# Softmax sums and the residual rows move from SBUF into PSUM in a cross-attention kernel, with the matching waits and small statistics buffers reworked

A Trainium2 kernel in raw Bass, reviewed for correctness before it was run.

## The reference

~~~python
import numpy as np
import jax
import jax.numpy as jnp
def _softmax(x, axis=-1):
    return jax.nn.softmax(x, axis=axis)
def _gelu(x):
    return jax.nn.gelu(x, approximate=True)
def _silu(x):
    return jax.nn.silu(x)
def _sigmoid(x):
    return jax.nn.sigmoid(x)
def _layernorm(x, axis=-1, eps=1e-05):
    m = jnp.mean(x, axis=axis, keepdims=True)
    v = jnp.var(x, axis=axis, keepdims=True)
    return (x - m) / jnp.sqrt(v + eps)
def _scatter_add(tgt, idx, src, axis=0):
    return tgt.at[idx].add(src)
def _segment_sum(src, seg, n):
    return jax.ops.segment_sum(src, seg, n)
kernel_name = 'mk_xattn_seq_d1_seqx_r2_5eebc4'
def setup_inputs(seed: int=0):
    np.random.seed(seed)
    _w = jnp.asarray
    def _rec_inputs():
        import jax
        import jax.numpy as jnp
        _rk = jax.random.key(seed)
        x = -0.0009896 + 1 * jax.random.normal(jax.random.fold_in(_rk, 1), (2, 2048, 512), jnp.float32)
        _lenS = 2048 - jax.random.randint(jax.random.fold_in(_rk, 7), (2,), 0, max(1, 2048 // 4) + 1, jnp.int32)
        _lenS2 = 77 - jax.random.randint(jax.random.fold_in(_rk, 8), (2,), 0, max(1, 77 // 4) + 1, jnp.int32)
        _ctx_768P = jax.random.normal(jax.random.fold_in(_rk, 11), (2, 16, 384), jnp.float32)
        _ctx_768c = jax.random.dirichlet(jax.random.fold_in(_rk, 511), 0.3 * jnp.ones((16,), jnp.float32), (2, 77))
        _ctx_768t = jnp.einsum('bsk,bkd->bsd', _ctx_768c, _ctx_768P)
        _ctx_768t = _ctx_768t * jax.lax.rsqrt(jnp.mean(jnp.square(_ctx_768t)) + 1e-12) * 0.953939
        ctx_768 = 0.00095986 + 0.999812 * (_ctx_768t + 0.3 * jax.random.normal(jax.random.fold_in(_rk, 611), (2, 77, 384), jnp.float32))
        _validS = jnp.arange(2048)[None, :] < _lenS[:, None]
        _validS2 = jnp.arange(77)[None, :] < _lenS2[:, None]
        _causal = jnp.tril(jnp.ones((2048, 2048), dtype=bool))
        mask_BxS2_if1 = jnp.where(jnp.ones((2, 77), dtype=bool), 1, 0).astype(jnp.int32)
        return (x, ctx_768, mask_BxS2_if1)
    x, ctx_768, mask_BxS2_if1 = _rec_inputs()
    def _L0_xattn_setup():
        import jax, jax.numpy as jnp
        import numpy as np
        import math
        H = 8
        D = 512
        D_I = 512
        D_L = 384
        EPS = 1e-05
        key = jax.random.key(seed)
        ks = jax.random.split(key, 8)
        B, NQ, NK = (8, 196, 128)
        img_embed = jax.random.normal(ks[0], (B, NQ, D_I), dtype=jnp.float32)
        sent_embed = jax.random.normal(ks[1], (B, NK, D_L), dtype=jnp.float32)
        atten_mask = jnp.ones((B, NK), dtype=jnp.int32)
        Wq = jax.random.normal(ks[2], (D_I, H * D), dtype=jnp.float32) * (1.0 / math.sqrt(D_I))
        Wk = jax.random.normal(ks[3], (D_L, H * D), dtype=jnp.float32) * (1.0 / math.sqrt(D_L))
        Wv = jax.random.normal(ks[4], (D_L, H * D), dtype=jnp.float32) * (1.0 / math.sqrt(D_L))
        Wo = jax.random.normal(ks[5], (H * D, D_I), dtype=jnp.float32) * (1.0 / math.sqrt(H * D))
        gamma = jnp.ones((D_I,), dtype=jnp.float32)
        beta = jnp.zeros((D_I,), dtype=jnp.float32)
        return {'img_embed': img_embed, 'sent_embed': sent_embed, 'atten_mask': atten_mask, 'Wq': Wq, 'Wk': Wk, 'Wv': Wv, 'Wo': Wo, 'gamma': gamma, 'beta': beta}
    _L0_xattn_all = _L0_xattn_setup()
    _L0_xattn_in = {k: v for k, v in _L0_xattn_all.items() if k in ('Wq', 'Wk', 'Wv', 'Wo', 'gamma', 'beta')}
    del _L0_xattn_all
    return {'x': x, 'ctx_768': ctx_768, 'mask_BxS2_if1': mask_BxS2_if1, 'L0_xattn_Wq': _L0_xattn_in['Wq'], 'L0_xattn_Wk': _L0_xattn_in['Wk'], 'L0_xattn_Wv': _L0_xattn_in['Wv'], 'L0_xattn_Wo': _L0_xattn_in['Wo'], 'L0_xattn_gamma': _L0_xattn_in['gamma'], 'L0_xattn_beta': _L0_xattn_in['beta']}
def reference(x, ctx_768, mask_BxS2_if1, L0_xattn_Wq, L0_xattn_Wk, L0_xattn_Wv, L0_xattn_Wo, L0_xattn_gamma, L0_xattn_beta):
    import jax
    import jax.numpy as jnp
    def _L0_xattn_ref(img_embed, sent_embed, atten_mask, Wq, Wk, Wv, Wo, gamma, beta):
        import jax, jax.numpy as jnp
        import numpy as np
        import math
        H = 8
        D = 512
        D_I = 512
        D_L = 384
        EPS = 1e-05
        B = img_embed.shape[0]
        Q = (img_embed @ Wq).reshape(B, -1, H, D).transpose(0, 2, 1, 3)
        K = (sent_embed @ Wk).reshape(B, -1, H, D).transpose(0, 2, 1, 3)
        V = (sent_embed @ Wv).reshape(B, -1, H, D).transpose(0, 2, 1, 3)
        score = jnp.einsum('bhqd,bhkd->bhqk', Q, K) / math.sqrt(D)
        mask = (atten_mask != 0)[:, None, None, :]
        score = jnp.where(mask, score, -jnp.inf)
        attn = jax.nn.softmax(score, axis=-1)
        ctx = jnp.einsum('bhqk,bhkd->bqhd', attn, V).reshape(B, -1, H * D)
        out = ctx @ Wo + img_embed
        mu = jnp.mean(out, axis=-1, keepdims=True)
        var = jnp.var(out, axis=-1, keepdims=True)
        return (out - mu) * jax.lax.rsqrt(var + EPS) * gamma + beta
    x = _L0_xattn_ref(x, ctx_768, mask_BxS2_if1, L0_xattn_Wq, L0_xattn_Wk, L0_xattn_Wv, L0_xattn_Wo, L0_xattn_gamma, L0_xattn_beta)
    return x
_drawn_inputs = setup_inputs
def setup_inputs(seed=0):
    import zlib
    import numpy as np
    out = dict(_drawn_inputs(seed))
    spreads = {'L0_xattn_gamma': (1.0, 0.2), 'L0_xattn_beta': (0.0, 0.1)}
    factors = {}
    for name, (base, spread) in spreads.items():
        noise = np.random.default_rng([zlib.crc32(name.encode()), seed]).standard_normal(out[name].shape)
        drawn = base * np.exp(spread * noise) if base else spread * noise
        out[name] = jnp.asarray(drawn.astype(out[name].dtype))
    for name, factor in factors.items():
        out[name] = (out[name] * factor).astype(out[name].dtype)
    return out
~~~

## The kernel before

This version passed the check below.

Parts that the change does not touch are left out, as marked.

~~~python
from contextlib import ExitStack
import concourse.bass as bass
from concourse import mybir
F32 = mybir.dt.float32
F32R = mybir.dt.float32r
I32 = mybir.dt.int32
ALU = mybir.AluOpType
ACT = mybir.ActivationFunctionType
AX_X = mybir.AxisListType.X
P = 128
BANK = 512
EPS = 1e-5
DMA_INC = 16
HALF_LOWEST = -3.0e38
PAD_FROM = 96
class Shapes:
    def __init__(self, x_tiles, ctx_t, w_proj, w_out, mask):
        self.tiles = x_tiles.shape[0]
        self.model_t = x_tiles.shape[2]
        self.model = self.model_t * P
        self.ctx_t = ctx_t.shape[1]
        self.toks = ctx_t.shape[2]
        self.batches, self.keys = mask.shape
        self.heads = w_proj.shape[0]
        self.dim = w_proj.shape[2] * P
        self.dim_t = self.dim // P
        self.row = self.heads * self.keys
        self.half = self.row // 2
        self.key_t = -(-self.row // P)
        self.per_batch = self.tiles // self.batches
        assert self.toks == self.batches * self.keys and self.half <= BANK and self.heads % 2 == 0
        assert 2 * self.toks <= BANK and self.model <= BANK and self.dim_t == self.model_t == 4
        assert self.batches == 2
    def key_rows(self, j):
        return min(P, self.row - j * P)
def transposes_during(s):
    plan, j = [], 0
    for h in range(s.heads + 1):
        ready = []
        while j < s.key_t and j * P + s.key_rows(j) <= s.keys * h:
            ready += [(j, b) for b in range(s.batches)]
            j += 1
        plan.append(ready)
    return plan
def build(nc, x_tiles, x_rows, ctx_t, wk, wq_t, wv, wo, mask, gamma, beta, out):
    s = Shapes(x_tiles, ctx_t, wk, wo, mask)
    T, H, USES = s.tiles, s.heads, 2 * s.heads
    W_RING, XT_RING, X_RING, XS_RING, OUT_RING = 3, 2, 3, 3, 3
    CHUNK = 2
    CHUNKS = T // CHUNK
    WARM_UP = 7
    FULL_PROJ, FULL_OUT = 2, 1
    plan = transposes_during(s)
    groups = [g for part in plan for g in part]
    group_no = {g: n for n, g in enumerate(groups)}
    with ExitStack() as stack:
        def sb(name, shape, dt=F32):
            return stack.enter_context(nc.sbuf_tensor(name, shape, dt))
        def sem(name):
            return stack.enter_context(nc.semaphore(name))
        ctx_sb = sb("ctx_sb", [P, s.ctx_t, s.toks])
        ctx_split = sb("ctx_split", [P, s.ctx_t, 2 * s.toks], F32R)
        identity = sb("identity", [P, P])
        gamma_sb = sb("gamma_sb", [P, s.model])
        beta_sb = sb("beta_sb", [P, s.model])
        mask_sb = sb("mask_sb", [P, s.toks], I32)
        mask_low = sb("mask_low", [P, s.toks])
        mask_bias = sb("mask_bias", [P, s.batches, s.row])
        minus_half = sb("minus_half", [P, 1])
        zeros = sb("zeros", [P, s.model], mybir.dt.bfloat16)
        with ExitStack() as raw:
            w_proj_sb = [raw.enter_context(nc.sbuf_tensor(f"w_proj{n}", [P, s.dim_t, s.ctx_t, P], F32))
                         for n in range(W_RING)]
            w_out_sb = [raw.enter_context(nc.sbuf_tensor(f"w_out{n}", [P, s.model_t, s.dim_t, P], F32))
                        for n in range(W_RING)]
        w_proj_lo = [sb(f"w_proj_lo{n}", [P, s.dim_t, s.ctx_t, P], F32R) for n in range(W_RING)]
        w_out_lo = [sb(f"w_out_lo{n}", [P, s.model_t, s.dim_t, P], F32R) for n in range(W_RING)]
        kv_t = [sb(f"kv_t{n}", [P, s.dim_t, 2 * s.toks], F32R) for n in range(2)]
        rest = [sb(f"rest{n}", [P, 2, s.toks]) for n in range(2)]
        w_out_hi1 = sb("w_out_hi1", [P, s.model_t, s.dim_t, P], F32R)
        a_hi = sb("a_hi", [P, s.model_t, s.batches, s.row], F32R)
        a_lo = sb("a_lo", [P, s.model_t, s.batches, s.row], F32R)
        vw_hi = sb("vw_hi", [P, s.batches, s.key_t, s.model], F32R)
        vw_lo = sb("vw_lo", [P, s.batches, s.key_t, s.model], F32R)
        xt_in = [sb(f"xt_in{n}", [P, CHUNK, s.model]) for n in range(XT_RING)]
        with ExitStack() as early:
            w_proj_hi = [early.enter_context(nc.sbuf_tensor(f"w_proj_hi{n}", [P, s.dim_t, s.ctx_t, P], F32R))
                         for n in range(2)]
        x_in = [sb(f"x_in{n}", [P, CHUNK, s.model]) for n in range(X_RING)]
        assert X_RING * CHUNK * s.model == 2 * s.ctx_t * s.dim
        xt_hi = [sb(f"xt_hi{n}", [P, s.model_t, P], F32R) for n in range(XS_RING)]
        xt_lo = [sb(f"xt_lo{n}", [P, s.model_t, P], F32R) for n in range(XS_RING)]
        prob1 = sb("prob1", [P, s.row])
        neg_max = [sb(f"neg_max{n}", [P, H]) for n in range(2)]
        sums = [sb(f"sums{n}", [P, H]) for n in range(2)]
        inv_sums = sb("inv_sums", [P, H])
        stats = sb("stats", [P, 1, 6])
        mean_var = [sb(f"mean_var{n}", [P, 2]) for n in range(2)]
        var_eps0 = sb("var_eps0", [P, 1])
        rstd0 = sb("rstd0", [P, 1])
        with nc.sbuf_tensor("w_out_hi0", [P, s.model_t, s.dim_t, P], F32R) as w_out_hi0, \
                nc.sbuf_tensor("vw_t", [P, s.model_t, s.batches, s.row], F32) as vw_t:
            w_out_hi = [w_out_hi0, w_out_hi1]
        masked = [sb(f"masked{n}", [P, s.row]) for n in range(2)]
        prob = [sb("prob0", [P, s.row]), prob1]
        assert s.dim_t * s.toks == s.row
        kv_full = prob1[:, :].rearrange("p (m k) -> p m k", m=s.dim_t)
        assert 3 * s.row <= s.dim_t * s.model
        pt_hi = [sb(f"pt_hi{n}", [P, s.key_t, P], F32R) for n in range(2)]
        pt_lo = [sb(f"pt_lo{n}", [P, s.key_t, P], F32R) for n in range(2)]
        resid = sb("resid", [P, s.model])
        centred = [sb(f"centred{n}", [P, s.model]) for n in range(2)]
        out_sb = [sb(f"out_sb{n}", [P, s.model]) for n in range(OUT_RING)]
        var_eps = [var_eps0, sb("var_eps1", [P, 1])]
        rstd = [rstd0, sb("rstd1", [P, 1])]
        stats_last = sb("stats_last", [P, 2, 6])
        pairs = [stack.enter_context(nc.psum_tensor(f"pair{n}", [P, 2, 512], F32)) for n in range(4)]
        ps_scores = pairs[1::-1]
        ps_pt = pairs[2]
        pt_blocks = ps_pt[:, :, :].rearrange("p a n -> p (a n)")[:, 0:s.key_t * P]\
            .rearrange("p (j q) -> p j q", q=P)
        ps_out = pairs[3]
        ps_proj = pairs[0:2]
        ps_outp = pairs[2:4]
        def ps_vw(h, b):
            return (ps_proj if h < H else ps_outp)[1][:, b, :]
        ld_ctx, ld_mask, ld_gamma, ld_beta = sem("ld_ctx"), sem("ld_mask"), sem("ld_gamma"), sem("ld_beta")
        ld_first = [sem(f"ld_first{n}") for n in range(s.dim_t)]
        ld_second = [sem(f"ld_second{n}") for n in range(s.dim_t)]
        ld_third = [sem(f"ld_third{n}") for n in range(2)]
        ld_w_proj = [sem(f"ld_w_proj{n}") for n in range(W_RING)]
        ld_w_out = [sem(f"ld_w_out{n}") for n in range(W_RING)]
        ld_xt = [sem(f"ld_xt{n}") for n in range(XT_RING)]
        ld_x = [sem(f"ld_x{n}") for n in range(X_RING)]
        stored = [sem(f"stored{n}") for n in range(OUT_RING)]
        stored_last = sem("stored_last")
        pe_proj, pe_outp, pe_vw = sem("pe_proj"), sem("pe_outp"), sem("pe_vw")
        pe_scores, pe_pt, pe_out = sem("pe_scores"), sem("pe_pt"), sem("pe_out")
        pe_last = sem("pe_last")
        act_ctx_hi, act_p_hi, act_o_hi = sem("act_ctx_hi"), sem("act_p_hi"), sem("act_o_hi")
        act_kv_hi, act_a_hi, act_vw_t, act_vw_hi = sem("act_kv_hi"), sem("act_a_hi"), sem("act_vw_t"), sem("act_vw_hi")
        act_xt_hi, act_exp, act_pt_hi = sem("act_xt_hi"), sem("act_exp"), sem("act_pt_hi")
        act_scaled = sem("act_scaled")
        dve_mask, dve_ctx_lo, dve_o_lo = sem("dve_mask"), sem("dve_ctx_lo"), sem("dve_o_lo")
        dve_kv_lo, dve_rest = sem("dve_kv_lo"), sem("dve_rest")
        dve_a_lo, dve_vw_t, dve_vw_lo = sem("dve_a_lo"), sem("dve_vw_t"), sem("dve_vw_lo")
        dve_masked, dve_max, dve_inv, dve_prob = sem("dve_masked"), sem("dve_max"), sem("dve_inv"), sem("dve_prob")
        dve_pt_lo, dve_resid, dve_stats, dve_mv = sem("dve_pt_lo"), sem("dve_resid"), sem("dve_stats"), sem("dve_mv")
        dve_ve, dve_p_lo = sem("dve_ve"), sem("dve_p_lo")
        dve_centred, dve_zero, dve_pad, dve_last = sem("dve_centred"), sem("dve_zero"), sem("dve_pad"), sem("dve_last")
        pool_const, pool_p_lo, pool_xt_lo = sem("pool_const"), sem("pool_p_lo"), sem("pool_xt_lo")
        pool_rstd, pool_out = sem("pool_rstd"), sem("pool_out")
        LAST = T - 1
        COLS = s.model // 2
        def last_cols(half):
            return ps_out[:, LAST % 2, 0:COLS] if half == 0 else ps_scores[(LAST - 1) % 2][:, 0, 0:COLS]
        def use(n, ring):
            return DMA_INC * (n // ring + 1)
        def first(pair):
            return pair[:, :, 0:s.toks]
        def second(pair):
            return pair[:, :, s.toks:2 * s.toks]
        def by_batch(ap):
            return ap.rearrange("p m (b k) -> p m b k", b=s.batches)
        def head_cols(t, half, h):
            return t[:, 2 * half:2 * half + 2, :, h * s.keys:(h + 1) * s.keys]
        def tile_cols(w, m):
            return w[:, m, :, :]
        def half_cols(w, half):
            return w[:, 2 * half:2 * half + 2, :, :]
        kv_scale = [float(s.dim) ** -0.5] * H + [1.0] * H
        block = stack.enter_context(nc.Block())
        @block.sync
        def _(sp):
# ... lines 175 to 182 left out
            def load_x(c):
                if c >= X_RING:
                    sp.wait_ge(dve_resid, CHUNK * (c - X_RING + 1))
                sp.dma_start(x_in[c % X_RING][:, :, :], x_v[:, CHUNK * c:CHUNK * (c + 1), :])\
                  .then_inc(ld_x[c % X_RING], DMA_INC)
# ... lines 188 to 224 left out
            for i in range(T + OUT_RING):
                if i % CHUNK == 0 and XT_RING + i // CHUNK < CHUNKS:
                    load_xt(XT_RING + i // CHUNK)
                if i % CHUNK == 0 and i >= 2 * CHUNK and X_RING <= i // CHUNK + 1 < CHUNKS:
                    load_x(i // CHUNK + 1)
                t = i - OUT_RING
                if t == LAST:
                    sp.wait_ge(dve_last, 1)
                    sp.dma_start(out[t * P:(t + 1) * P, 0:COLS], out_sb[t % OUT_RING][:, 0:COLS])\
# ... lines 234 to 242 left out
        def _(pe):
            def short_product(pair, bank, w_hi, w_lo, moving, m, tiles):
                steps = [(w, n, k) for k in range(tiles) for w, n in ((w_hi, 2 * s.toks), (w_lo, s.toks))]
                steps[-2:] = steps[:-3:-1]
                for at, (w, n, k) in enumerate(steps):
                    mm = pe.matmul(pair[:, bank, 0:n], w[:, m, k, :], moving[:, k, 0:n],
                                   start=(at == 0), stop=(at == len(steps) - 1))
                return mm
            def full_product(pair, bank, w, moving, m, tiles):
                for k in range(tiles):
                    mm = pe.matmul(pair[:, bank, 0:s.toks], w[:, m, k, :], moving[:, k, 0:s.toks],
                                   start=(k == 0), stop=(k == tiles - 1))
                return mm
            def wait_kv(u, half):
                if u < FULL_OUT:
# ... lines 258 to 260 left out
            def project_full(u):
                for m in range(s.dim_t):
                    half = m // 2
                    pe.wait_ge((ld_first, ld_second)[u][m], DMA_INC)
                    if m % 2 == 0 and u > 0:
                        wait_kv(u - 1, half)
                    mm = full_product(ps_proj[half], m % 2, w_proj_sb[u], ctx_sb, m, s.ctx_t)
                    if m % 2:
                        mm.then_inc(pe_proj, 1)
            def project(u):
                for m in range(s.dim_t):
                    half = m // 2
                    if m % 2 == 0:
# ... lines 274 to 278 left out
                        wait_kv(u - 1, half)
                    if m == 2 and u > H + 1:
                        pe.wait_ge(dve_vw_lo, sum(len(part) for part in plan[:u - 1 - H]))
                    mm = short_product(ps_proj[half], m % 2, w_proj_hi[u % 2], w_proj_lo[u % W_RING],
# ... lines 283 to 294 left out
            def out_product(u):
                wait_kv(u, 1)
                for m in range(s.model_t):
# ... lines 298 to 307 left out
                    if m % 2:
                        mm.then_inc(pe_outp, 1)
                    if m == 1 and u >= H:
                        transpose_vw(u - H)
            def transpose_vw(h):
                for j, b in plan[h]:
                    n, rows = group_no[j, b], s.key_rows(j)
                    pe.wait_ge(dve_vw_t, 2 * h)
                    if n >= 2:
                        pe.wait_ge(dve_vw_lo, n - 1)
                    if h < H - 1:
                        wait_kv(H + h + 1, 1)
                    elif h == H - 1:
                        pe.wait_ge(dve_masked, 1)
                    for m in range(s.model_t):
                        mm = pe.transpose(ps_vw(h, b)[0:rows, m * P:(m + 1) * P],
                                          vw_t[:, m, b, j * P:j * P + rows], identity[:, :])
                    mm.then_inc(pe_vw, 1)
            def scores(i):
                b = i // s.per_batch
                pe.wait_ge(act_xt_hi, i + 1)
                pe.wait_ge(pool_xt_lo, i + 1)
                if i >= 2:
                    pe.wait_ge(dve_masked, i - 1)
                hi, lo = xt_hi[i % XS_RING], xt_lo[i % XS_RING]
                passes = [(hi, a_hi), (hi, a_lo), (lo, a_hi)]
                for k in range(s.model_t):
                    for n, (xs, a) in enumerate(passes):
                        for half in range(2):
                            mm = pe.matmul(ps_scores[i % 2][:, half, 0:s.half], xs[:, k, :],
                                           a[:, k, b, half * s.half:(half + 1) * s.half],
                                           start=(k == 0 and n == 0),
                                           stop=(k == s.model_t - 1 and n == len(passes) - 1))
                mm.then_inc(pe_scores, 1)
            def transpose_prob(i):
                pe.wait_ge(dve_prob, i + 1)
                if i >= 1:
                    pe.wait_ge(dve_pt_lo, i)
                for j in range(s.key_t):
                    rows = s.key_rows(j)
                    mm = pe.transpose(ps_pt[0:rows, j // 4, (j % 4) * P:(j % 4 + 1) * P],
                                      prob[i % 2][:, j * P:j * P + rows], identity[:, :])
                mm.then_inc(pe_pt, 1)
            def out_rows(i):
                b = i // s.per_batch
                pe.wait_ge(dve_pt_lo, i + 1)
                if i >= 2:
                    pe.wait_ge(dve_resid, i - 1)
                hi, lo = pt_hi[i % 2], pt_lo[i % 2]
                passes = [(hi, vw_hi), (hi, vw_lo), (lo, vw_hi)]
                for j in range(s.key_t):
                    for n, (ps, v) in enumerate(passes):
                        mm = pe.matmul(ps_out[:, i % 2, 0:s.model], ps[:, j, :], v[:, b, j, :],
                                       start=(j == 0 and n == 0),
                                       stop=(j == s.key_t - 1 and n == len(passes) - 1))
                mm.then_inc(pe_out, 1)
            def last_out_rows():
                b = LAST // s.per_batch
                pe.wait_ge(dve_pt_lo, LAST + 1)
                pe.wait_ge(dve_resid, LAST - 1)
                pe.wait_ge(dve_masked, LAST)
                hi, lo = pt_hi[LAST % 2], pt_lo[LAST % 2]
                passes = [(hi, vw_hi), (hi, vw_lo), (lo, vw_hi)]
                for half in range(2):
                    cols = slice(half * COLS, (half + 1) * COLS)
                    for j in range(s.key_t):
                        for n, (ps, v) in enumerate(passes):
                            mm = pe.matmul(last_cols(half), ps[:, j, :], v[:, b, j, cols],
                                           start=(j == 0 and n == 0),
                                           stop=(j == s.key_t - 1 and n == len(passes) - 1))
                    mm.then_inc(pe_last, 1)
            pe.wait_ge(dve_zero, 1)
            for _ in range(WARM_UP):
                pe.matmul(pairs[3][:, 0, 0:s.model], zeros[:, 0:P], zeros[:, :], start=True, stop=True)
            pe.wait_ge(ld_ctx, DMA_INC)
            project_full(0)
            for u in range(USES):
                if u + 1 < FULL_PROJ:
                    project_full(u + 1)
                elif u + 1 < USES:
                    if u + 1 == FULL_PROJ:
                        pe.wait_ge(dve_ctx_lo, 1)
                    project(u + 1)
                if u == USES - 1:
                    pe.wait_ge(dve_a_lo, 2 * H)
                    wait_kv(USES - 1, 1)
                    scores(0)
                if u < FULL_OUT:
                    out_product_full(u)
                else:
                    out_product(u)
                if u == H:
                    pe.wait_ge(pool_const, 2)
            scores(1)
            pe.wait_ge(dve_vw_t, 2 * H)
            transpose_vw(H)
            transpose_prob(0)
            for i in range(2, T - 1):
                scores(i)
                if i == 2:
                    pe.wait_ge(dve_vw_lo, len(groups))
                if i < T - 2:
# ... lines 410 to 420 left out
        def _(act):
# ... lines 422 to 427 left out
            def round_ctx():
                act.wait_ge(ld_ctx, DMA_INC)
                act.activation(ctx_split[:, :, 0:s.toks], ctx_sb[:, :, :], ACT.Copy).then_inc(act_ctx_hi, 1)
            def round_w_proj(u):
                act.wait_ge(ld_w_proj[u % W_RING], use(u - (W_RING if u % W_RING < 2 else 0), W_RING))
# ... lines 433 to 444 left out
            def round_kv(u):
# ... lines 446 to 448 left out
                for half in range(2):
                    act.wait_ge(pe_proj, 2 * u + half + 1)
                    act.activation(to[:, 2 * half:2 * half + 2, 0:s.toks], first(ps_proj[half]),
                                   ACT.Copy, scale=kv_scale[u]).then_inc(act_kv_hi, 1)
            def take_out_product(u, half):
# ... lines 454 to 456 left out
            def split_vw(h):
                for j, b in plan[h]:
                    rows = s.key_rows(j)
                    act.wait_ge(pe_vw, group_no[j, b] + 1)
                    if rows < P:
                        act.wait_ge(dve_pad, 2 * s.batches)
                    act.activation(vw_hi[0:rows, b, j, :], ps_vw(h, b)[0:rows, 0:s.model], ACT.Copy)\
                       .then_inc(act_vw_hi, 1)
            def split_xt(i):
# ... lines 466 to 472 left out
            def exps(i):
                act.wait_ge(dve_max, i + 1)
                for h in range(H):
                    cols = slice(h * s.keys, (h + 1) * s.keys)
                    e = act.activation(prob[i % 2][:, cols], masked[i % 2][:, cols], ACT.Exp,
                                       bias=neg_max[i % 2][:, h:h + 1], accum_out=sums[i % 2][:, h:h + 1])
                e.then_inc(act_exp, 1)
            def split_pt(i):
# ... lines 481 to 484 left out
            def scale(i):
                c = centred[i % 2][:, :]
                act.wait_ge(pool_rstd, i + 1)
                act.wait_ge(dve_centred, i + 1)
                act.activation(c, c, ACT.Copy, scale=rstd[i % 2][:, 0:1]).then_inc(act_scaled, 1)
            early_xt = [u for u in range(H + 1, USES) if not plan[u - H]][:XS_RING]
            assert len(early_xt) == XS_RING
            round_ctx()
            round_kv(0)
# ... lines 494 to 523 left out
            act.wait_ge(dve_last, 2)
            act.dma_start(out[LAST * P:T * P, COLS:s.model], out_sb[LAST % OUT_RING][:, COLS:s.model])\
               .then_inc(stored_last, DMA_INC)
        @block.vector
        def _(dve):
            dve.memset(zeros[:, :], 0.0).then_inc(dve_zero, 1)
            for v in (vw_hi, vw_lo):
                for b in range(s.batches):
                    dve.memset(v[PAD_FROM:P, b, s.key_t - 1, :].bitcast(F32), 0.0).then_inc(dve_pad, 1)
            def split_ctx():
                dve.wait_ge(act_ctx_hi, 1)
                dve.tensor_tensor(ctx_split[:, :, s.toks:2 * s.toks], ctx_sb[:, :, :],
                                  ctx_split[:, :, 0:s.toks].bitcast(F32), ALU.subtract).then_inc(dve_ctx_lo, 1)
            def split_first_rounded():
                u = FULL_PROJ
# ... lines 539 to 543 left out
            def bias_of_mask():
# ... lines 545 to 547 left out
                dve.wait_ge(dve_mask, 1)
                low = mask_low[:, :].rearrange("p (b k) -> p b k", b=s.batches).unsqueeze(2)\
                    .to_broadcast([P, s.batches, H, s.keys])
                dve.tensor_tensor(mask_bias[:, :, :].rearrange("p b (h k) -> p b h k", h=H), low, low, ALU.add)\
                   .then_inc(dve_mask, 1)
# ... lines 553 to 559 left out
            def next_rest():
                rests[0] += 1
                return rest[rests[0] % 2]
            def split_kv(u):
                for half in range(2):
                    tiles = kv_t[u % 2][:, 2 * half:2 * half + 2, :]
                    dve.wait_ge(act_kv_hi, 2 * u + half + 1)
                    if u < FULL_PROJ:
                        dve.scalar_tensor_tensor(out=tiles[:, :, s.toks:2 * s.toks], in0=first(ps_proj[half]),
                                                 scalar=kv_scale[u], in1=tiles[:, :, 0:s.toks].bitcast(F32),
                                                 op0=ALU.mult, op1=ALU.subtract).then_inc(dve_kv_lo, 1)
                        continue
                    r = next_rest()
                    dve.scalar_tensor_tensor(out=r[:, :, :], in0=first(ps_proj[half]), scalar=kv_scale[u],
                                             in1=tiles[:, :, 0:s.toks].bitcast(F32), op0=ALU.mult,
                                             op1=ALU.subtract).then_inc(dve_rest, 1)
                    dve.wait_ge(dve_rest, rests[0])
                    dve.scalar_tensor_tensor(out=tiles[:, :, s.toks:2 * s.toks], in0=second(ps_proj[half]),
                                             scalar=kv_scale[u], in1=r[:, :, :], op0=ALU.mult, op1=ALU.add)\
                       .then_inc(dve_kv_lo, 1)
            def take_out_product(u, half):
                pair = ps_outp[half]
                if u < FULL_OUT:
                    dve.wait_ge(act_a_hi, 2 * u + half + 1)
                    dve.tensor_tensor(head_cols(a_lo, half, u), by_batch(first(pair)),
                                      head_cols(a_hi, half, u).bitcast(F32), ALU.subtract).then_inc(dve_a_lo, 1)
                elif u < H:
                    r = by_batch(next_rest()[:, :, :])
                    dve.wait_ge(act_a_hi, 2 * u + half + 1)
                    dve.tensor_tensor(r, by_batch(first(pair)), head_cols(a_hi, half, u).bitcast(F32), ALU.subtract)\
                       .then_inc(dve_rest, 1)
                    dve.wait_ge(dve_rest, rests[0])
                    dve.tensor_tensor(head_cols(a_lo, half, u), by_batch(second(pair)), r, ALU.add)\
                       .then_inc(dve_a_lo, 1)
                else:
                    sum_to = head_cols(vw_t, half, u - H)
                    dve.wait_ge(act_vw_t, 2 * (u - H) + half + 1)
                    dve.tensor_tensor(sum_to, by_batch(second(pair)), sum_to, ALU.add).then_inc(dve_vw_t, 1)
            def split_vw(h):
                for j, b in plan[h]:
                    rows = s.key_rows(j)
                    dve.wait_ge(act_vw_hi, group_no[j, b] + 1)
                    if rows < P:
                        dve.wait_ge(dve_pad, 2 * s.batches)
                    dve.tensor_tensor(vw_lo[0:rows, b, j, :], ps_vw(h, b)[0:rows, 0:s.model],
                                      vw_hi[0:rows, b, j, :].bitcast(F32), ALU.subtract).then_inc(dve_vw_lo, 1)
            def mask_and_max(i):
                b = i // s.per_batch
                dve.wait_ge(pe_scores, i + 1)
                if i >= 2:
                    dve.wait_ge(act_exp, i - 1)
                dve.tensor_tensor(masked[i % 2][:, :].rearrange("p (a k) -> p a k", a=2), ps_scores[i % 2][:, :, 0:s.half],
                                  mask_bias[:, b, :].rearrange("p (a k) -> p a k", a=2), ALU.add)\
                   .then_inc(dve_masked, 1)
                dve.wait_ge(dve_masked, i + 1)
                dve.tensor_reduce(neg_max[i % 2][:, :], masked[i % 2][:, :].rearrange("p (h k) -> p h k", h=H), AX_X,
                                  ALU.max, negate=True).then_inc(dve_max, 1)
            def normalise(i):
                dve.wait_ge(act_exp, i + 1)
                dve.wait_ge(dve_prob, i)
                dve.reciprocal(inv_sums[:, :], sums[i % 2][:, :]).then_inc(dve_inv, 1)
                dve.wait_ge(dve_inv, i + 1)
                by_head = prob[i % 2][:, :].rearrange("p (h k) -> p h k", h=H)
                dve.tensor_tensor(by_head, by_head, inv_sums[:, :].unsqueeze(2).to_broadcast([P, H, s.keys]),
                                  ALU.mult).then_inc(dve_prob, 1)
            def split_pt(i):
                dve.wait_ge(act_pt_hi, i + 1)
                dve.tensor_tensor(pt_lo[i % 2][:, :, :], pt_blocks, pt_hi[i % 2][:, :, :].bitcast(F32),
                                  ALU.subtract).then_inc(dve_pt_lo, 1)
            def residual(i):
                c = i // CHUNK
                dve.wait_ge(pe_out, i + 1)
                dve.wait_ge(ld_x[c % X_RING], use(c, X_RING))
                dve.wait_ge(dve_centred, i)
                if i == 0:
                    dve.wait_ge(ld_gamma, DMA_INC)
                y = resid[:, :]
                dve.tensor_tensor(y, ps_out[:, i % 2, 0:s.model], x_in[c % X_RING][:, i % CHUNK, :], ALU.add)\
                   .then_inc(dve_resid, 1)
                dve.wait_ge(dve_resid, i + 1)
                dve.bn_stats(stats[:, 0, :], y).then_inc(dve_stats, 1)
                dve.wait_ge(dve_stats, i + 1)
                mv = mean_var[i % 2]
                dve.bn_aggr(mv[:, :], stats[:, 0, :]).then_inc(dve_mv, 1)
                centre(i)
            def centre(i):
                y, mv = resid[:, :], mean_var[i % 2]
                dve.wait_ge(dve_mv, i + 1)
                if i >= 2:
                    dve.wait_ge(pool_rstd, i - 1)
                dve.tensor_scalar(var_eps[i % 2][:, :], mv[:, 1:2], EPS, None, ALU.add).then_inc(dve_ve, 1)
                if 2 <= i < LAST:
                    dve.wait_ge(pool_out, i - 1)
                elif i == LAST:
                    dve.wait_ge(pool_out, LAST - 1)
                dve.scalar_tensor_tensor(out=centred[i % 2][:, :], in0=y, scalar=mv[:, 0:1], in1=gamma_sb[:, :],
                                         op0=ALU.subtract, op1=ALU.mult).then_inc(dve_centred, 1)
            def last_residual():
                c = LAST // CHUNK
                dve.wait_ge(ld_x[c % X_RING], use(c, X_RING))
                dve.wait_ge(dve_centred, LAST)
                for half in range(2):
                    cols = slice(half * COLS, (half + 1) * COLS)
                    dve.wait_ge(pe_last, half + 1)
                    dve.tensor_tensor(resid[:, cols], last_cols(half), x_in[c % X_RING][:, LAST % CHUNK, cols], ALU.add)\
                       .then_inc(dve_resid, 1)
                    dve.wait_ge(dve_resid, LAST + half + 1)
                    dve.bn_stats(stats_last[:, half, :], resid[:, cols]).then_inc(dve_stats, 1)
                dve.wait_ge(dve_stats, LAST + 2)
                dve.bn_aggr(mean_var[LAST % 2][:, :], stats_last[:, :, :]).then_inc(dve_mv, 1)
                centre(LAST)
                dve.wait_ge(pool_rstd, T)
                dve.wait_ge(dve_centred, T)
                last = LAST % OUT_RING
                dve.wait_ge(stored[last], DMA_INC * (LAST // OUT_RING))
                for half in range(2):
                    cols = slice(half * COLS, (half + 1) * COLS)
                    dve.scalar_tensor_tensor(out=out_sb[last][:, cols], in0=centred[LAST % 2][:, cols],
                                             scalar=rstd[LAST % 2][:, 0:1], in1=beta_sb[:, cols], op0=ALU.mult,
                                             op1=ALU.add).then_inc(dve_last, 1)
            split_ctx()
            bias_of_mask()
            for u in range(USES):
                if u + 1 < USES:
                    split_kv(u + 1)
                if u + 2 == FULL_PROJ:
                    split_first_rounded()
                if u == USES - 1:
                    mask_and_max(0)
                take_out_product(u, 0)
                if u >= H:
                    split_vw(u - H)
                if u + 1 < USES:
                    split_w_out(u + 1)
                take_out_product(u, 1)
            normalise(0)
            mask_and_max(1)
            split_vw(H)
            split_pt(0)
            mask_and_max(2)
            normalise(1)
            split_pt(1)
            normalise(2)
            for i in range(3, T - 1):
                mask_and_max(i)
                residual(i - 3)
                if i == T - 2:
                    mask_and_max(T - 1)
                normalise(i)
                split_pt(i - 1)
            normalise(T - 1)
            split_pt(T - 2)
            residual(T - 4)
# ... lines 713 to 717 left out
        def _(pool):
# ... lines 719 to 730 left out
            def inverse_deviation(i):
                pool.wait_ge(dve_ve, i + 1)
                if i >= 2:
                    pool.wait_ge(act_scaled, i - 1)
                pool.tensor_tensor(rstd[i % 2][:, :], var_eps[i % 2][:, :], minus_half[:, :], ALU.pow).then_inc(pool_rstd, 1)
            def shift(i):
                pool.wait_ge(act_scaled, i + 1)
# ... lines 738 to 751 left out
            for i in range(1, T + 3):
                if i + 2 < T:
                    split_xt(i + 2)
                if i >= 3:
                    inverse_deviation(i - 3)
                    if i - 3 < LAST:
                        shift(i - 3)
def kernel(x, ctx_768, mask_BxS2_if1, L0_xattn_Wq, L0_xattn_Wk, L0_xattn_Wv, L0_xattn_Wo, L0_xattn_gamma,
# ... lines 760 to 762 left out
    from concourse.bass_utils import run_bass_kernel_spmd
    batches, queries, model = x.shape
    _, keys, ctx_width = ctx_768.shape
    dim = 512
    heads = L0_xattn_Wk.shape[1] // dim
    x, ctx = np.asarray(x), np.asarray(ctx_768)
    def by_partition(w):
        w = np.asarray(w)
        return w.reshape(w.shape[0] // P, P, heads, dim // P, P).transpose(2, 1, 3, 0, 4)
    def tall(w):
        w = np.asarray(w)
        return w.reshape(heads, dim // P, P, w.shape[1] // P, P).transpose(0, 2, 3, 1, 4)
    arrays = {
        "x_tiles": x.reshape(batches * queries // P, P, model // P, P).transpose(0, 3, 2, 1),
        "x_rows": x.reshape(batches * queries, model),
        "ctx_t": ctx.reshape(batches * keys, ctx_width // P, P).transpose(2, 1, 0),
        "wk": by_partition(L0_xattn_Wk),
        "wq_t": tall(np.asarray(L0_xattn_Wq).T),
# ... lines 781 to 788 left out
    aps = {n: nc.dram_tensor(n, a.shape, mybir.dt.from_np(a.dtype), kind="ExternalInput").ap()
           for n, a in arrays.items()}
    out = nc.dram_tensor("out", (batches * queries, model), F32, kind="ExternalOutput").ap()
    build(nc, out=out, **aps)
    result = run_bass_kernel_spmd(nc, [arrays], core_ids=[0])
    return result.results[0]["out"].reshape(batches, queries, model)
~~~

## The change

The change places the per-head exponential sums and their reciprocals in the unused last columns of the PSUM pair that holds the transposed probabilities. It also adds the residual in place in the output bank, so that the statistics and the centring read PSUM directly. The tensor engine now waits for the centring of tile i-2 before it refills that output bank. The small statistics tensors are merged, so the SBUF layout becomes simpler and slightly smaller.

~~~diff
--- before.py
+++ after.py
@@ -91,14 +91,12 @@
         xt_hi = [sb(f"xt_hi{n}", [P, s.model_t, P], F32R) for n in range(XS_RING)]
         xt_lo = [sb(f"xt_lo{n}", [P, s.model_t, P], F32R) for n in range(XS_RING)]
         prob1 = sb("prob1", [P, s.row])
         neg_max = [sb(f"neg_max{n}", [P, H]) for n in range(2)]
-        sums = [sb(f"sums{n}", [P, H]) for n in range(2)]
-        inv_sums = sb("inv_sums", [P, H])
-        stats = sb("stats", [P, 1, 6])
+        stats = sb("stats", [P, 2, 6])
         mean_var = [sb(f"mean_var{n}", [P, 2]) for n in range(2)]
-        var_eps0 = sb("var_eps0", [P, 1])
-        rstd0 = sb("rstd0", [P, 1])
+        var_eps = [sb(f"var_eps{n}", [P, 1]) for n in range(2)]
+        rstd = [sb(f"rstd{n}", [P, 1]) for n in range(2)]
         with nc.sbuf_tensor("w_out_hi0", [P, s.model_t, s.dim_t, P], F32R) as w_out_hi0, \
                 nc.sbuf_tensor("vw_t", [P, s.model_t, s.batches, s.row], F32) as vw_t:
             w_out_hi = [w_out_hi0, w_out_hi1]
         masked = [sb(f"masked{n}", [P, s.row]) for n in range(2)]
@@ -110,17 +108,19 @@
         pt_lo = [sb(f"pt_lo{n}", [P, s.key_t, P], F32R) for n in range(2)]
         resid = sb("resid", [P, s.model])
         centred = [sb(f"centred{n}", [P, s.model]) for n in range(2)]
         out_sb = [sb(f"out_sb{n}", [P, s.model]) for n in range(OUT_RING)]
-        var_eps = [var_eps0, sb("var_eps1", [P, 1])]
-        rstd = [rstd0, sb("rstd1", [P, 1])]
-        stats_last = sb("stats_last", [P, 2, 6])
         pairs = [stack.enter_context(nc.psum_tensor(f"pair{n}", [P, 2, 512], F32)) for n in range(4)]
         ps_scores = pairs[1::-1]
         ps_pt = pairs[2]
         pt_blocks = ps_pt[:, :, :].rearrange("p a n -> p (a n)")[:, 0:s.key_t * P]\
             .rearrange("p (j q) -> p j q", q=P)
         ps_out = pairs[3]
+        def small(n):
+            at = BANK - (n + 1) * H
+            return ps_pt[:, 1, at:at + H]
+        assert 2 * s.toks + 3 * H <= BANK and (s.key_t - 4) * P + 3 * H <= BANK
+        sums, inv_sums = [small(0), small(1)], small(2)
         ps_proj = pairs[0:2]
         ps_outp = pairs[2:4]
         def ps_vw(h, b):
             return (ps_proj if h < H else ps_outp)[1][:, b, :]
@@ -351,9 +351,9 @@
             def out_rows(i):
                 b = i // s.per_batch
                 pe.wait_ge(dve_pt_lo, i + 1)
                 if i >= 2:
-                    pe.wait_ge(dve_resid, i - 1)
+                    pe.wait_ge(dve_centred, i - 1)
                 hi, lo = pt_hi[i % 2], pt_lo[i % 2]
                 passes = [(hi, vw_hi), (hi, vw_lo), (lo, vw_hi)]
                 for j in range(s.key_t):
                     for n, (ps, v) in enumerate(passes):
@@ -363,9 +363,9 @@
                 mm.then_inc(pe_out, 1)
             def last_out_rows():
                 b = LAST // s.per_batch
                 pe.wait_ge(dve_pt_lo, LAST + 1)
-                pe.wait_ge(dve_resid, LAST - 1)
+                pe.wait_ge(dve_centred, LAST - 1)
                 pe.wait_ge(dve_masked, LAST)
                 hi, lo = pt_hi[LAST % 2], pt_lo[LAST % 2]
                 passes = [(hi, vw_hi), (hi, vw_lo), (lo, vw_hi)]
                 for half in range(2):
@@ -616,12 +616,12 @@
                                   ALU.max, negate=True).then_inc(dve_max, 1)
             def normalise(i):
                 dve.wait_ge(act_exp, i + 1)
                 dve.wait_ge(dve_prob, i)
-                dve.reciprocal(inv_sums[:, :], sums[i % 2][:, :]).then_inc(dve_inv, 1)
+                dve.reciprocal(inv_sums, sums[i % 2]).then_inc(dve_inv, 1)
                 dve.wait_ge(dve_inv, i + 1)
                 by_head = prob[i % 2][:, :].rearrange("p (h k) -> p h k", h=H)
-                dve.tensor_tensor(by_head, by_head, inv_sums[:, :].unsqueeze(2).to_broadcast([P, H, s.keys]),
+                dve.tensor_tensor(by_head, by_head, inv_sums.unsqueeze(2).to_broadcast([P, H, s.keys]),
                                   ALU.mult).then_inc(dve_prob, 1)
             def split_pt(i):
                 dve.wait_ge(act_pt_hi, i + 1)
                 dve.tensor_tensor(pt_lo[i % 2][:, :, :], pt_blocks, pt_hi[i % 2][:, :, :].bitcast(F32),
@@ -632,19 +632,19 @@
                 dve.wait_ge(ld_x[c % X_RING], use(c, X_RING))
                 dve.wait_ge(dve_centred, i)
                 if i == 0:
                     dve.wait_ge(ld_gamma, DMA_INC)
-                y = resid[:, :]
+                y = ps_out[:, i % 2, 0:s.model]
                 dve.tensor_tensor(y, ps_out[:, i % 2, 0:s.model], x_in[c % X_RING][:, i % CHUNK, :], ALU.add)\
                    .then_inc(dve_resid, 1)
                 dve.wait_ge(dve_resid, i + 1)
                 dve.bn_stats(stats[:, 0, :], y).then_inc(dve_stats, 1)
                 dve.wait_ge(dve_stats, i + 1)
                 mv = mean_var[i % 2]
                 dve.bn_aggr(mv[:, :], stats[:, 0, :]).then_inc(dve_mv, 1)
-                centre(i)
-            def centre(i):
-                y, mv = resid[:, :], mean_var[i % 2]
+                centre(i, y)
+            def centre(i, y):
+                mv = mean_var[i % 2]
                 dve.wait_ge(dve_mv, i + 1)
                 if i >= 2:
                     dve.wait_ge(pool_rstd, i - 1)
                 dve.tensor_scalar(var_eps[i % 2][:, :], mv[:, 1:2], EPS, None, ALU.add).then_inc(dve_ve, 1)
@@ -663,12 +663,12 @@
                     dve.wait_ge(pe_last, half + 1)
                     dve.tensor_tensor(resid[:, cols], last_cols(half), x_in[c % X_RING][:, LAST % CHUNK, cols], ALU.add)\
                        .then_inc(dve_resid, 1)
                     dve.wait_ge(dve_resid, LAST + half + 1)
-                    dve.bn_stats(stats_last[:, half, :], resid[:, cols]).then_inc(dve_stats, 1)
+                    dve.bn_stats(stats[:, half, :], resid[:, cols]).then_inc(dve_stats, 1)
                 dve.wait_ge(dve_stats, LAST + 2)
-                dve.bn_aggr(mean_var[LAST % 2][:, :], stats_last[:, :, :]).then_inc(dve_mv, 1)
-                centre(LAST)
+                dve.bn_aggr(mean_var[LAST % 2][:, :], stats[:, :, :]).then_inc(dve_mv, 1)
+                centre(LAST, resid[:, :])
                 dve.wait_ge(pool_rstd, T)
                 dve.wait_ge(dve_centred, T)
                 last = LAST % OUT_RING
                 dve.wait_ge(stored[last], DMA_INC * (LAST // OUT_RING))
~~~

## The check

The check is the build for the chip, then a run in the instruction-level simulator with its race detector on. The run must end, and the outputs must be finite and agree with the reference within bounds. The ways it can end:

A. it passes
B. a data race: two accesses to the same memory (SBUF, PSUM or DRAM) that nothing orders, a PSUM bank conflict among them
C. a semaphore race: a wait that different increments can meet, or an increment or clear that is not ordered with a wait and can change what the wait sees
D. deadlock or hang: instructions wait on each other for ever, whether the build finds the cycle, the simulator stops, or the run times out
E. NaN or inf turns up in an output or on the way
F. wrong values: finite, but they differ from the reference by more than the check allows
G. a read of memory that was never written or still holds another tile's data, or an access out of bounds
H. the build refuses the kernel: no space, an operand or instruction that the hardware rules do not allow, or a check of the builder such as low-precision accumulation
I. the chip stops the program with an error

## The review, before the run

Sizes: 8 heads, 77 keys, row 616, key_t 5, toks 154, T 32.

**Residual in place in `ps_out`.** `residual(i)` writes and reads bank i%2 of pair 3, and `centre(i, y)` is the last reader. `out_rows(i)` now has `pe.wait_ge(dve_centred, i - 1)`, which means centre(i-2) is done, the last user of that bank. `last_out_rows` waits for `LAST - 1`, so centre(T-3) has freed bank 1. Both counts are right.

**Deadlock.** In the steady loop, `dve_pt_lo >= i+1` already comes after residual(i-2) in DVE order, so the stronger wait adds nothing. In the tail, out_rows(T-2) additionally needs centre(T-4), which depends on earlier tiles' pool and ACT work. No cycle shows in the code given.

**PSUM operand rules.** Each DVE instruction has one PSUM tensor input: `reciprocal`, the `by_head` multiply, the in-place add, `bn_stats` and `centre`. Everything in PSUM is fp32. The accumulator output into PSUM is a small build risk.

**SBUF.** `stats` grows by 6 floats, while `sums`, `inv_sums` and `stats_last` drop 36. The overlay of `masked`, `prob0` and later tensors on `w_out_hi0`/`vw_t` still starts at one common address. Using `stats[:, 0, :]` for every tile is ordered by `dve_mv` and `dve_centred`.

**Bytes in pair 2.** `small(0..2)` takes columns 504–511, 496–503 and 488–495 of bank 1. Transposes use columns 0–127 there and out-products 0–307, so no bytes overlap. Reuse of `sums[i%2]` is ordered as before: exps(i) follows mask_and_max(i), which follows normalise(i-2). A start flag clears bits and not data, so the sums survive a transpose.

**Bank 1 of pair 2.** This deserves the least trust. Before the change its users formed a chain: PE transpose, ACT split_pt, DVE split_pt, then PE again. Now ACT writes `accum_out=sums[i % 2][:, h:h + 1]` there, and normalise reads and writes there. The Trainium skill's PSUM page says any two different engines on the same bank and quadrant collide, even at disjoint columns. The only wait in `exps` is `act.wait_ge(dve_max, i + 1)`, which says nothing about other users of this bank that are not ordered before `mask_and_max(i)`. The assert checks columns only.

The ACT main sequence is not shown, so both orders need testing for tile 1. DVE runs normalise(0), mask_and_max(1), split_vw(H), split_pt(0).

- If ACT runs split_pt(0) and then exps(1), `dve_max` is already 2 before DVE starts split_pt(0). `act_pt_hi` releases the DVE read of `pt_blocks`, which includes bank 1, while ACT goes straight on to write `sums[1]` there. Nothing orders the two.
- If ACT runs exps(1) and then split_pt(0), `transpose_prob(0)` needs only `dve_prob >= 1`. PE can write block j=4 into bank 1 during exps(1).

Tile 2 has the same problem, because mask_and_max(2) precedes normalise(1) and split_pt(1). With split_pt(1) first on ACT, exps(2) meets DVE split_pt(1). With exps(2) first, it meets normalise(1) and transpose_prob(1).

The steady loop is clean only if ACT runs split_pt(i-1) before exps(i), since DVE puts normalise(i) before split_pt(i-1). In the other order, normalise(i) also meets ACT's split_pt(i-1) read.

At u = USES-1, exps(0) is released by mask_and_max(0), before DVE's take_out_product(15, 0) reads pair 2. Unless ACT places exps(0) after split_vw(H), that pair is open as well.

The existing `last_cols` puts its two halves in different banks, so the rest of the kernel does keep engines apart by bank. The change adds no wait that does so for the sums. It passes only if the detector compares bytes alone.

**Numerics.** The formulas are unchanged and stay in fp32, so wrong values are unlikely.

Chances: A 27%, B 62%, C 1%, D 2%, E 1%, F 2%, G 1%, H 3%, I 1%.

Forecast: B

## The result

The version failed with a data race.

~~~text
PsumBankConflict: PSUM bank conflict (core 0): Activation WRITE(pair2) and the earlier PE WRITE(pair2) both use PSUM bank 5, partitions 0-31, and nothing orders them: the earlier instruction is PE instruction #895 and engine Activation is only synchronized with PE instructions through #879. Two engines may not access one 2048-byte PSUM bank within the same 32-partition quadrant at the same time, reads included and whether or not their bytes overlap (here partitions 0-127 on PE and 0-127 on Activation): the bank is one single-ported RAM per partition and the hardware does not arbitrate. On trn2 the NEFF runs to completion and NRT reports TRAINIUM_NC_ERROR_TYPE_PSUM_COLLISION (NRT_EXEC_COMPLETED_WITH_ERR, code 1004), a colliding read can return corrupted data and a colliding Activation or DVE write is mostly dropped; measured for every pairing of a PE write, an Activation read or write and a DVE read or write in one block, clean across quadrants and across banks. Order the two with a semaphore wait, or put them on different banks. (neuron-cc's scheduler fences such pairs, in a pass concourse does not run; Tile serializes the accesses to each PSUM bank.)
Prior Instruction I-1384 :  PE Matmult out=[dt.float32@pair2_set+512:[[1024, 128], [1, 308]]] in=[dt.float32r@kv_t1_set+924:[[1232, 128], [1, 308]], dt.float32r@w_out_hi1_set+896:[[2048, 128], [1, 128]]] start_tensor_calc=False stop_tensor_calc=True tile_size=(128, 128) tile_position=(0, 0)  update:S[pe_outp]++1
Current Instruction I-3327 : ACT Activation wait:S[dve_max]>=1 out=[dt.float32@prob0_set:[[616, 128], [1, 77]], dt.float32@pair2_set+1016:[[1024, 128], [1, 1]]] in=[dt.float32@masked0_set:[[616, 128], [1, 77]], dt.float32@neg_max0_set:[[8, 128], [1, 1]], 1, 0] func=ActivationFunctionType.Exp 
~~~

## The repair

A later version passed the same check. Against the failing version:

~~~diff
--- before.py
+++ after.py
@@ -86,46 +86,46 @@
         with ExitStack() as early:
             w_proj_hi = [early.enter_context(nc.sbuf_tensor(f"w_proj_hi{n}", [P, s.dim_t, s.ctx_t, P], F32R))
                          for n in range(2)]
         x_in = [sb(f"x_in{n}", [P, CHUNK, s.model]) for n in range(X_RING)]
         assert X_RING * CHUNK * s.model == 2 * s.ctx_t * s.dim
         xt_hi = [sb(f"xt_hi{n}", [P, s.model_t, P], F32R) for n in range(XS_RING)]
         xt_lo = [sb(f"xt_lo{n}", [P, s.model_t, P], F32R) for n in range(XS_RING)]
         prob1 = sb("prob1", [P, s.row])
         neg_max = [sb(f"neg_max{n}", [P, H]) for n in range(2)]
-        stats = sb("stats", [P, 2, 6])
+        sums = [sb(f"sums{n}", [P, H]) for n in range(2)]
+        inv_sums = sb("inv_sums", [P, H])
+        stats = sb("stats", [P, 1, 6])
         mean_var = [sb(f"mean_var{n}", [P, 2]) for n in range(2)]
-        var_eps = [sb(f"var_eps{n}", [P, 1]) for n in range(2)]
-        rstd = [sb(f"rstd{n}", [P, 1]) for n in range(2)]
+        var_eps0 = sb("var_eps0", [P, 1])
+        rstd0 = sb("rstd0", [P, 1])
         with nc.sbuf_tensor("w_out_hi0", [P, s.model_t, s.dim_t, P], F32R) as w_out_hi0, \
                 nc.sbuf_tensor("vw_t", [P, s.model_t, s.batches, s.row], F32) as vw_t:
             w_out_hi = [w_out_hi0, w_out_hi1]
         masked = [sb(f"masked{n}", [P, s.row]) for n in range(2)]
         prob = [sb("prob0", [P, s.row]), prob1]
         assert s.dim_t * s.toks == s.row
         kv_full = prob1[:, :].rearrange("p (m k) -> p m k", m=s.dim_t)
         assert 3 * s.row <= s.dim_t * s.model
         pt_hi = [sb(f"pt_hi{n}", [P, s.key_t, P], F32R) for n in range(2)]
         pt_lo = [sb(f"pt_lo{n}", [P, s.key_t, P], F32R) for n in range(2)]
         resid = sb("resid", [P, s.model])
         centred = [sb(f"centred{n}", [P, s.model]) for n in range(2)]
         out_sb = [sb(f"out_sb{n}", [P, s.model]) for n in range(OUT_RING)]
+        var_eps = [var_eps0, sb("var_eps1", [P, 1])]
+        rstd = [rstd0, sb("rstd1", [P, 1])]
+        stats_last = sb("stats_last", [P, 2, 6])
         pairs = [stack.enter_context(nc.psum_tensor(f"pair{n}", [P, 2, 512], F32)) for n in range(4)]
         ps_scores = pairs[1::-1]
         ps_pt = pairs[2]
         pt_blocks = ps_pt[:, :, :].rearrange("p a n -> p (a n)")[:, 0:s.key_t * P]\
             .rearrange("p (j q) -> p j q", q=P)
         ps_out = pairs[3]
-        def small(n):
-            at = BANK - (n + 1) * H
-            return ps_pt[:, 1, at:at + H]
-        assert 2 * s.toks + 3 * H <= BANK and (s.key_t - 4) * P + 3 * H <= BANK
-        sums, inv_sums = [small(0), small(1)], small(2)
         ps_proj = pairs[0:2]
         ps_outp = pairs[2:4]
         def ps_vw(h, b):
             return (ps_proj if h < H else ps_outp)[1][:, b, :]
         ld_ctx, ld_mask, ld_gamma, ld_beta = sem("ld_ctx"), sem("ld_mask"), sem("ld_gamma"), sem("ld_beta")
         ld_first = [sem(f"ld_first{n}") for n in range(s.dim_t)]
         ld_second = [sem(f"ld_second{n}") for n in range(s.dim_t)]
         ld_third = [sem(f"ld_third{n}") for n in range(2)]
         ld_w_proj = [sem(f"ld_w_proj{n}") for n in range(W_RING)]
@@ -611,22 +611,22 @@
                 dve.tensor_tensor(masked[i % 2][:, :].rearrange("p (a k) -> p a k", a=2), ps_scores[i % 2][:, :, 0:s.half],
                                   mask_bias[:, b, :].rearrange("p (a k) -> p a k", a=2), ALU.add)\
                    .then_inc(dve_masked, 1)
                 dve.wait_ge(dve_masked, i + 1)
                 dve.tensor_reduce(neg_max[i % 2][:, :], masked[i % 2][:, :].rearrange("p (h k) -> p h k", h=H), AX_X,
                                   ALU.max, negate=True).then_inc(dve_max, 1)
             def normalise(i):
                 dve.wait_ge(act_exp, i + 1)
                 dve.wait_ge(dve_prob, i)
-                dve.reciprocal(inv_sums, sums[i % 2]).then_inc(dve_inv, 1)
+                dve.reciprocal(inv_sums[:, :], sums[i % 2][:, :]).then_inc(dve_inv, 1)
                 dve.wait_ge(dve_inv, i + 1)
                 by_head = prob[i % 2][:, :].rearrange("p (h k) -> p h k", h=H)
-                dve.tensor_tensor(by_head, by_head, inv_sums.unsqueeze(2).to_broadcast([P, H, s.keys]),
+                dve.tensor_tensor(by_head, by_head, inv_sums[:, :].unsqueeze(2).to_broadcast([P, H, s.keys]),
                                   ALU.mult).then_inc(dve_prob, 1)
             def split_pt(i):
                 dve.wait_ge(act_pt_hi, i + 1)
                 dve.tensor_tensor(pt_lo[i % 2][:, :, :], pt_blocks, pt_hi[i % 2][:, :, :].bitcast(F32),
                                   ALU.subtract).then_inc(dve_pt_lo, 1)
             def residual(i):
                 c = i // CHUNK
                 dve.wait_ge(pe_out, i + 1)
                 dve.wait_ge(ld_x[c % X_RING], use(c, X_RING))
@@ -658,21 +658,21 @@
                 c = LAST // CHUNK
                 dve.wait_ge(ld_x[c % X_RING], use(c, X_RING))
                 dve.wait_ge(dve_centred, LAST)
                 for half in range(2):
                     cols = slice(half * COLS, (half + 1) * COLS)
                     dve.wait_ge(pe_last, half + 1)
                     dve.tensor_tensor(resid[:, cols], last_cols(half), x_in[c % X_RING][:, LAST % CHUNK, cols], ALU.add)\
                        .then_inc(dve_resid, 1)
                     dve.wait_ge(dve_resid, LAST + half + 1)
-                    dve.bn_stats(stats[:, half, :], resid[:, cols]).then_inc(dve_stats, 1)
+                    dve.bn_stats(stats_last[:, half, :], resid[:, cols]).then_inc(dve_stats, 1)
                 dve.wait_ge(dve_stats, LAST + 2)
-                dve.bn_aggr(mean_var[LAST % 2][:, :], stats[:, :, :]).then_inc(dve_mv, 1)
+                dve.bn_aggr(mean_var[LAST % 2][:, :], stats_last[:, :, :]).then_inc(dve_mv, 1)
                 centre(LAST, resid[:, :])
                 dve.wait_ge(pool_rstd, T)
                 dve.wait_ge(dve_centred, T)
                 last = LAST % OUT_RING
                 dve.wait_ge(stored[last], DMA_INC * (LAST // OUT_RING))
                 for half in range(2):
                     cols = slice(half * COLS, (half + 1) * COLS)
                     dve.scalar_tensor_tensor(out=out_sb[last][:, cols], in0=centred[LAST % 2][:, cols],
                                              scalar=rstd[LAST % 2][:, 0:1], in1=beta_sb[:, cols], op0=ALU.mult,
~~~

## Which parts matter

Each of these was run through the same check:

- only the part of the repair at lines 620 to 623 (from `dve.reciprocal(inv_sums, sums[i % 2]).then_inc(dve_inv, 1)`) of the failing version: failed with a data race, as before
- the repair without its part at lines 118 to 122 (from `def small(n):`) of the failing version: failed with a data race, as before
- the repair without its part at lines 667 to 669 (from `dve.bn_stats(stats[:, half, :], resid[:, cols]).then_inc(dve_stats, 1)`) of the failing version: was refused by the build ("IndexError: index 1 for dimension 1 is out of range [0, 1) for [128, 1, 6]. Note bass does not support negative indexing. /   line 792, in kernel: build(nc, out=out, **aps) /   line 527, in build: @block.vector")

## Why

**The fault.** These lines put the softmax sums and their reciprocals in the second bank of pair 2:

`at = BANK - (n + 1) * H`
`return ps_pt[:, 1, at:at + H]`
`sums, inv_sums = [small(0), small(1)], small(2)`

That bank already has other users. `ps_outp = pairs[2:4]` makes it a target of the out-products, and `ps_pt = pairs[2]` makes it a target of the probability transposes. The assert proves only that the columns differ. PSUM must be kept apart by bank and quadrant, so ACT gained a new write to a shared bank and no wait was added for it.

**How the message arises.** The ACT instruction waits `S[dve_max]>=1` and writes `pair2_set+1016`. Since 1016 = 512 + 504, this is column 504 of bank 1, the first element of `small(0)`. It is therefore the h = 0 step of `exps(0)`. With two banks per pair, pair 2 bank 1 is PSUM bank 5.

The PE instruction writes 308 columns from `pair2_set+512`. Its weight offset 896 is 1·512 + 3·128, so m = 1 and k = 3. Its `kv_t1` offset 924 is 3·308, again k = 3.

ACT already follows `scores(0)` through `pe_scores`, `dve_masked` and `dve_max`. The matmul must then come later in PE order, and the only later out-product is `out_product(15)`. The numbers agree: #879 to #895 is 16 matmuls, two blocks of eight for m = 0 and m = 1. So #879 is the end of `scores(0)`.

In PE code order at u = 15, `scores(0)` comes first and the out-product second. The end of `scores(0)` releases `mask_and_max(0)` on DVE, and that releases `exps(0)` on ACT. PE meanwhile goes on into `out_product(15)`. The matmul carries the `pe_outp` increment, so an earlier ACT wait for that count would have ordered the two. The message shows that ACT had made no such wait.

**The repair.** It allocates `sums` and `inv_sums` in SBUF again and deletes `small` with its rebinding. ACT's accumulator output then no longer touches bank 5. This cures the conflict: the two instructions stop sharing a bank.

The runs confirm which part does it. Without the deletion of `small`, the race remains, because the later assignment `sums, inv_sums = ...` overrides the SBUF tensors. The `[:, :]` edit in `normalise` alone also leaves the race, since it only slices the same PSUM bytes.

The `stats_last` lines have nothing to do with the race. Leaving them out fails the build, because the repair shrinks `stats` to one row while `stats[:, half, :]` still asks for row 1. The moves of `var_eps` and `rstd` do not concern the race either.

The in-place residual in `ps_out`, `centre(LAST, resid[:, :])` and the waits on `dve_centred` all stay in the passing version, so they were not at fault.

A smaller repair would be to allocate `sums` and `inv_sums` in SBUF, delete `small`, restore the slices in `normalise`, and keep the merged `stats` and the new `var_eps`/`rstd` layout (not run).

**Not settled.** The message names one conflict. Whether later pairs also collide is not shown, such as `exps` with `transpose_prob` or with DVE's `split_pt`. ACT's main sequence is left out, so its full order is known only as far as the message implies.

## On a chip

Yes, if the two writes overlap in time. By the Trainium skill's PSUM page, the hardware does not arbitrate accesses by two engines to one bank and quadrant: the run ends with status 1004, and a colliding ACT write is mostly dropped, which here would leave the reciprocal to read the bank's earlier contents or TensorE's data in place of the sum. How often they would overlap in this kernel is not shown.

## The review in hindsight

The letter and the cause were right. The deciding step was that the only wait in `exps` is on `dve_max`, "which says nothing about other users of this bank" that are not ordered before `mask_and_max(i)`, together with "The assert checks columns only."

The review also named the right instruction, `exps(0)` at u = USES-1, but gave it a partner other than the one in the message. It set `exps(0)` against DVE's `take_out_product(15, 0)`, while the tool met PE's `out_product(15)`. The list of the bank's users, "PE transpose, ACT split_pt, DVE split_pt, then PE again", leaves out the out-products, although the line on columns counts them. The PE loop shows the pair: `scores(0)` stands just before the out-product, and the wait in `exps(0)` reaches nothing later on PE than `scores(0)`.

The condition "Unless ACT places exps(0) after split_vw(H)" also went unchecked against DVE's wait on `act_vw_t`, which must reach 15 for that read. If ACT raises it in its own `take_out_product`, whose body is left out, an `exps(0)` placed earlier on ACT is ordered before the DVE read. That pair would then be closed.

The tile 1 and tile 2 pairs were worked out as possibilities in either ACT order. No run tests them.

## What to carry to other kernels

When a small tensor moves into spare columns of a PSUM bank, list every engine that uses that bank in every phase of the kernel, not only the phase the tensor belongs to. Then find a wait between each pair on different engines. An assert that columns do not overlap does not show that the engines are kept apart, because the unit is the bank and the 32-partition quadrant. An overlap between engines that was harmless while the tensor lay in SBUF can become a conflict after the move.
